# A change to a kernel

A Trainium2 kernel in raw Bass. Each change is traced through the code before it is run; then its result is given, and at the end why.

## The inputs

From the reference program:

~~~python
kernel_name = 'mk_gnn_resnorm_d4_gnn_r64_3ea19b'
~~~

The reference program's inputs, by name, type and shape:

~~~text
x: float32 [100000, 64]
src: int32 [50000]
dst: int32 [50000]
edge_attr_16: float32 [50000, 16]
L0_gnn_W: float32 [64, 64]
L0_gnn_c: float32 [1]
L1_gnn_W1_1: float32 [64, 64]
L1_gnn_W2_1: float32 [64, 64]
L1_gnn_W1_2: float32 [64, 64]
L1_gnn_W2_2: float32 [64, 64]
L2_gnn_W: float32 [64, 256]
L2_gnn_att_src: float32 [1, 4, 64]
L2_gnn_att_dst: float32 [1, 4, 64]
L2_gnn_bias: float32 [64]
L3_gnn_W: float32 [64, 64]
L3_gnn_a: float32 [144, 1]
~~~

## The kernel

This version passes the check below. Parts that the changes do not touch are left out, as marked.

~~~python
import itertools
import math
from contextlib import ExitStack
import concourse.bass as bass
from concourse import mybir
F32 = mybir.dt.float32
I32 = mybir.dt.int32
BF16 = mybir.dt.bfloat16
F16 = mybir.dt.float16
ALU = mybir.AluOpType
ACT = mybir.ActivationFunctionType
AX = mybir.AxisListType
# ... lines 13 to 32 left out
LAST_E = E - P * ROW_E
IN_E = ROW_E + 1
J = 8
T = TILES
NCH = T // J
RUN_STEPS = " ".join(f"run{j} head{(j - 1) % J}" for j in range(J))
LEVELS = 16
COLS = (1 << LEVELS) // P
IN_COLS = 9
# ... lines 42 to 47 stand in the diff
        self.n = i * unroll + r
        self.slot = r % unroll
        self.k = i + r // unroll
def stages(eng, count, unroll, skew, body, tail=0):
    def single(n):
        body(*[Chunk(0, n - s, unroll) if 0 <= n - s < count else None for s in range(skew + 1)])
    first = skew + unroll
    for n in range(first):
        single(n)
    loops = (count - first - tail) // unroll
    with eng.Fori(0, loops) as i:
        for u in range(unroll):
            body(*[Chunk(i, first + u - s, unroll) for s in range(skew + 1)])
    for n in range(first + loops * unroll, count + skew):
        single(n)
# ... lines 63 to 81 left out
    def after(self, n, q=0):
# ... lines 83 to 456 left out
def place(nc, g, x, sem):
    ctx = ExitStack()
    with ctx:
# ... lines 460 to 471 left out
        with nc.Block() as block:
            @block.sync
            def _(sp):
                def body(c0, c1, c2):
                    if c0:
                        h = c0.slot
                        if not (isinstance(c0.n, int) and c0.n < 4):
                            sp.wait_ge(shifted.sem, shifted.after(c0.n - 4, "centre"))
                            sp.nop(nofuse=True)
                        if isinstance(c0.n, int) and c0.n == CH - 1:
                            sp.dma_start(flat(xin[0:TAIL, h, :, :]), x[(CH - 1) * NODES:N, :]
                                         .rearrange("(p j) k -> p (j k)", j=GROUP)).then_inc(loaded[h], 16)
                        else:
                            sp.dma_start(flat(xin[:, h, :, :]), chunk_rows(x, c0.n, D)).then_inc(loaded[h], 16)
                    if c2:
                        sp.wait_ge(shifted.sem, shifted.after(c2.n, "shift"))
                        sp.nop(nofuse=True)
                        sp.wait_ge(tailed.sem, tailed.after(c2.n, "tails"))
                        sp.nop(nofuse=True)
                        sp.dma_start(chunk_rows(g.T0, c2.n, D + 4), flat(row[:, c2.slot, :, :])).then_inc(stored[c2.slot], 16)
                stages(sp, CH, 4, 2, body, tail=1)
# ... lines 493 to 495 left out
            def _(a):
                def body(c0, c1, c2, c3):
                    if c2:
                        n, h = c2.n, c2.slot
                        a.wait_ge(spread.sem, spread.after(n, "inverse"))
                        rooted.done(a.activation(small[:, h, 3, :], small[:, h, 2, :], ACT.Sqrt), "root")
                    if c1:
                        n, h, b = c1.n, c1.slot, c1.slot % 2
                        a.wait_ge(stored[h], c1.k * 16)
                        for i, name in enumerate(("nh2", "s1", "zs", "ez")):
                            last = a.activation(row[:, h, :, D + i:D + i + 1], per_node(name, n), ACT.Copy)
                        tailed.done(last, "tails")
                        a.wait_ge(shifted.sem, shifted.after(n, "centre"))
                        if not (isinstance(n, int) and n < 2):
                            a.wait_ge(spread.sem, spread.after(n - 2, "sum"))
                        squared.done(a.activation(squares[:, b, :, :], centred[:, h, :, :], ACT.Square), "squares")
                    if c3:
                        n, h = c3.n, c3.slot
                        a.wait_ge(ones, 1)
                        a.wait_ge(scaled.sem, scaled.after(n, "x1"))
                        a.dma_start(chunk_rows(g.X1, n, D + 1), flat(x1[:, h, :, :])).then_inc(x1_stored[h], 16)
                stages(a, CH, 4, 3, body)
# ... lines 518 to 520 left out
            def _(v):
                v.memset(x1[:, :, :, D:], 1.0).then_inc(ones, 1)
                def body(c0, c1, c2, c3):
                    if c1:
                        n, h = c1.n, c1.slot
                        v.wait_ge(loaded[h], (c1.k + 1) * 16)
                        v.wait_ge(stored[h], c1.k * 16)
                        shifted.done(v.tensor_tensor(row[:, h, :, 0:D], xin[:, h, :, :], per_node("shift", n).to_broadcast([P, GROUP, D]), ALU.add), "shift")
                        if not (isinstance(n, int) and n < 4):
                            v.wait_ge(scaled.sem, scaled.after(n - 4, "x1"))
                        shifted.done(v.tensor_tensor(centred[:, h, :, :], xin[:, h, :, :], per_node("centre", n).to_broadcast([P, GROUP, D]), ALU.add), "centre")
                    if c2:
                        n, h, b = c2.n, c2.slot, c2.slot % 2
                        v.wait_ge(squared.sem, squared.after(n, "squares"))
                        spread.done(v.tensor_reduce(small[:, h, 0, :], squares[:, b, :, :], AX.X, ALU.add), "sum")
                        v.wait_ge(spread.sem, spread.after(n, "sum"))
                        spread.done(v.tensor_scalar(small[:, h, 1, :], small[:, h, 0, :], 1.0 / D, LN_EPS, ALU.mult, ALU.add), "var")
                        v.wait_ge(spread.sem, spread.after(n, "var"))
                        spread.done(v.reciprocal(small[:, h, 2, :], small[:, h, 1, :]), "inverse")
                    if c3:
                        n, h = c3.n, c3.slot
                        v.wait_ge(rooted.sem, rooted.after(n, "root"))
                        v.wait_ge(x1_stored[h], c3.k * 16)
                        scaled.done(v.tensor_tensor(x1[:, h, :, 0:D], centred[:, h, :, :], per(small[:, h, 3, :]), ALU.mult), "x1")
                stages(v, CH, 4, 3, body)
# ... lines 546 to 565 left out
def sort_edges(nc, g, src, dst, l3_a, attr, x, sem):
# ... lines 567 to 569 left out
    with whole:
        words = whole.enter_context(nc.sbuf_tensor("sort_words", [P, ORDERS, 3, COLS], F32))
        ctx = ExitStack()
        with ctx:
# ... lines 574 to 611 left out
            with nc.Block() as block:
                @block.sync
                def _(sp):
# ... lines 615 to 623 left out
                    def body(c0):
                        if c0:
                            h = c0.slot
                            if not (isinstance(c0.n, int) and c0.n < 4):
                                sp.wait_ge(turn_pe.sem, turn_pe.after(c0.n - 4))
                                sp.nop(nofuse=True)
                            if isinstance(c0.n, int) and c0.n == CH - 1:
                                sp.dma_start(flat(xin[0:TAIL, h, :, :]), x[(CH - 1) * NODES:N, :]
                                             .rearrange("(p j) k -> p (j k)", j=GROUP)).then_inc(x_loaded[h], 16)
                            else:
                                sp.dma_start(flat(xin[:, h, :, :]), chunk_rows(x, c0.n, D)).then_inc(x_loaded[h], 16)
                    stages(sp, CH, 4, 0, body, tail=1)
# ... lines 636 to 798 left out
                        if 4 <= n <= CH + 3:
                            sums_out(n - 4)
                        if n in turns:
                            land(1, turns[n])
                        spare_copy(1, n)
                        if n < CH:
                            x_rows(n)
        sem.clear()
        lay_out_edges(nc, g, words, sem)
# ... lines 808 to 814 stand in the diff
    TOP = WSTATE - H
    RING = 4
    SKEW = {"heads": 7, "edge": 5}[kind]
    ctx = ExitStack()
    with ctx:
        def sb(label, shape, dt=F32):
            return ctx.enter_context(nc.sbuf_tensor(f"{name}_{label}", shape, dt))
        def ps(label, shape):
            return ctx.enter_context(nc.psum_tensor(f"{name}_{label}", shape, F32))
# ... lines 824 to 876 left out
        gathered, flagged, filed = (sem.quad(f"{name}_{x}") for x in ("gathered", "flagged", "filed"))
# ... lines 878 to 884 left out
        with nc.Block() as block:
            @block.sync
            def _(sp):
                if kind == "heads":
# ... lines 889 to 913 left out
                    stages(sp, NCH, RING, SKEW, rows)
                    for h in range(RING):
                        sp.wait_ge(x3_kept[h], len(range(h, NCH, RING)) * 16)
                if kind == "edge":
# ... lines 918 to 926 left out
                    stages(sp, NCH, RING, 2, own_rows)
            @block.gpsimd
            def _(gp):
                gp.wait_ge(set_up, 1)
                def body(*c):
                    gather, scatter = c[0], c[-1]
                    if gather:
                        n, h, k = gather.n, gather.slot, gather.k
                        if not (isinstance(n, int) and n < RING):
# ... lines 936 to 941 stand in the diff
                    if scatter:
                        n, h, k = scatter.n, scatter.slot, scatter.k
                        if kind == "heads":
                            gp.wait_ge(row_done.sem, row_done.after(n))
                            gp.wait_ge(row_copied.sem, row_copied.after(n))
                        else:
                            gp.wait_ge(sums_dve.sem, sums_dve.after(n, "a0"))
# ... lines 949 to 954 stand in the diff
                                                  bounds_check=NP - 1, oob_is_err=False).then_inc(filed[h], 16)
                unrolled(NCH, SKEW, body)
                if kind == "heads":
                    for h in range(RING):
                        gp.wait_ge(sums_kept[h], len(range(h, NCH, RING)) * 16)
                    gp.indirect_dma_start(out=head[:, :], out_offset=None, in_=g.SUMS[:, :],
                                          in_offset=bass.IndirectOffsetOnAxis(ap=g.head_at[s][:, :], axis=0)).then_inc(head_back, 16)
                for h in range(RING):
                    gp.wait_ge(filed[h], len(range(h, NCH, RING)) * 16 * J)
# ... lines 964 to 975 left out
            def _(v):
# ... lines 977 to 1021 left out
                def loop_logs(c, count):
# ... lines 1023 to 1027 left out
                    if count == J:
                        v.wait_ge(x3_loaded[h], (c.k + 1) * 16)
                        v.wait_ge(acc.sem, acc.after(n, summed))
                        v.wait_ge(filed[h], c.k * 16 * J)
                    else:
                        v.wait_ge(filed[h], len(range(h, NCH, RING)) * 16 * J)
# ... lines 1034 to 1079 left out
                def x3_rows(c, count):
                    n, h, b = c.n, c.slot, c.slot % 2
                    if count == J:
                        v.wait_ge(filed[h], c.k * 16 * J)
                        v.wait_ge(x3_kept[h], c.k * 16)
                    else:
                        v.wait_ge(filed[h], len(range(h, NCH, RING)) * 16 * J)
# ... lines 1087 to 1090 left out
                        v.wait_ge(x3_turn.sem, x3_turn.after(n - 2))
                    x3_made.done(v.tensor_tensor(x3_c[:, b, 0:count, :], y[:, b, 0:count, :],
                                                 small[:, 3, 0:count].unsqueeze(2).to_broadcast([P, count, D]), ALU.mult))
                def closing(c):
                    v.wait_ge(x3_product.sem, x3_product.after(c.n))
                    if not (isinstance(c.n, int) and c.n == NCH):
                        v.tensor_copy(g.own_d[:, bass.ds(c.n * J, J), 0], x3_scores[:, :, 0])
                    row_done.done(v.tensor_copy(row[:, c.slot, :, 0:2], x3_scores[:, :, :]))
                def scores(c):
# ... lines 1100 to 1106 stand in the diff
                        need(dve, "s1")
                        dve.done(v.tensor_tensor(tmp[:, 1, :, 0], tmp[:, 0, :, 0], g.contrib[s][:, bass.ds(n * J, J)], ALU.add), "s2")
                        need(dve, "s2")
                        dve.done(v.scalar_tensor_tensor(out=score[:, b, :, 0], in0=tmp[:, 1, :, 0], scalar=SLOPE, in1=tmp[:, 1, :, 0],
                                                        op0=ALU.mult, op1=ALU.max), "score")
                    else:
                        dve.done(v.tensor_tensor(tmp[:, 0, :, :], ot[:, :, 4:8], g.own_a[:, bass.ds(n * J, J), :], ALU.add), "sadd")
                        need(dve, "sadd")
                        dve.done(v.scalar_tensor_tensor(out=score[:, b, :, :], in0=tmp[:, 0, :, :], scalar=SLOPE, in1=tmp[:, 0, :, :],
# ... lines 1116 to 1241 left out
                stages(v, NCH, RING, SKEW, body)
# ... lines 1243 to 1308 left out
            def _(a):
                a.wait_ge(set_up, 1)
                def body(*c):
                    attending, end = c[1], c[3]
                    if kind == "heads" and c[6]:
                        x3_copy(c[6])
                    if kind == "heads" and c[5]:
                        roots(c[5], J)
                    if kind == "heads" and end:
                        spread_shares(end)
                    if kind == "heads" and c[4]:
                        turned_rows(c[4], J)
                    if kind == "heads" and end:
                        loop_products(end, J)
                    if kind == "heads" and c[4]:
                        squares_of(c[4], J)
                    if kind == "edge" and c[3]:
                        n, h = c[3].n, c[3].slot
                        a.wait_ge(filed[h], c[3].k * 16 * J)
                        a.wait_ge(x3_loaded[h], (c[3].k + 1) * 16)
                        own_rows(c[3], J)
                    if attending:
                        attend(attending)
# ... lines 1332 to 1377 left out
                stages(a, NCH, RING, SKEW, body)
# ... lines 1379 to 1383 left out
                if kind == "edge":
                    a.wait_ge(set_up, 3)
                    a.wait_ge(filed[FIX.slot], len(range(FIX.slot, NCH, RING)) * 16 * J)
# ... lines 1387 to 1396 left out
            def _(t):
                t.wait_ge(set_up, 1)
                def body(*c):
                    if kind == "heads":
                        if c[6]:
                            turn_x3(c[6])
                        if c[4]:
                            convolved(c[4], J)
                        if c[6]:
                            score_x3(c[6])
                        if c[3]:
                            turn(c[3])
# ... lines 1409 to 1443 left out
                stages(t, NCH, RING, SKEW, body)
# ... lines 1445 to 1476 left out
def attend_edges0(nc, g, sem):
    name, s, RING, SKEW = "e0", 0, 4, 7
    W, COUNT, TOP, WSTATE = D + 4, D + 1, D + 2, D + 3
    NH2, S1, ZS, EZ = range(D, D + 4)
    ctx = ExitStack()
    with ctx:
# ... lines 1483 to 1506 left out
        gathered, filed = (sem.quad(f"{name}_{q}") for q in ("gathered", "filed"))
# ... lines 1508 to 1525 left out
        with nc.Block() as block:
            @block.gpsimd
            def _(gp):
                gp.wait_ge(set_up, 1)
                def body(*c):
                    if c[0]:
                        n, h, k = c[0].n, c[0].slot, c[0].k
                        if begun(c[0], RING):
# ... lines 1534 to 1542 stand in the diff
                    if c[7]:
                        n, h, k = c[7].n, c[7].slot, c[7].k
                        gp.wait_ge(x1_made.sem, x1_made.after(n))
# ... lines 1546 to 1551 stand in the diff
                                                  bounds_check=NP - 1, oob_is_err=False).then_inc(filed[h], 16)
                unrolled(NCH, SKEW, body)
                gp.wait_ge(acc.sem, acc.after(NCH - RING, "weights"))
                gp.indirect_dma_start(out=mine[:, FIX.slot, 0, :], out_offset=None, in_=g.T0[:, :],
                                      in_offset=bass.IndirectOffsetOnAxis(ap=g.index[s][:, 0, T:], axis=0)).then_inc(own_row, 16)
                for h in range(RING):
                    gp.wait_ge(filed[h], len(range(h, NCH, RING)) * 16 * J)
                gp.wait_ge(x1_made.sem, x1_made.after(NCH))
                gp.wait_ge(rooted.sem, rooted.after(NCH, "rstd"))
# ... lines 1561 to 1566 left out
            def _(v):
# ... lines 1568 to 1604 left out
                def products(c):
# ... lines 1606 to 1616 left out
                    v.wait_ge(gathered[h], (c.k + 1) * 32 * J)
# ... lines 1618 to 1795 left out
                def x1_rows(c, count):
                    n, h, b = c.n, c.slot, c.slot % 2
                    if count == J:
                        v.wait_ge(filed[h], c.k * 16 * J)
                    else:
                        v.wait_ge(filed[h], len(range(h, NCH, RING)) * 16 * J)
# ... lines 1802 to 1804 left out
                stages(v, NCH, RING, SKEW, body)
# ... lines 1806 to 1842 left out
            def _(a):
# ... lines 1844 to 1886 left out
                def rows_copied(c):
                    n, h = c.n, c.slot
                    a.wait_ge(gathered[h], (c.k + 1) * 32 * J)
# ... lines 1890 to 1934 left out
                def roots(c, count):
                    n, h, b = c.n, c.slot, c.slot % 2
                    a.wait_ge(filed[h], (c.k if count == J else len(range(h, NCH, RING))) * 16 * J)
# ... lines 1938 to 1941 left out
                stages(a, NCH, RING, SKEW, body)
# ... lines 1943 to 1957 left out
            def _(t):
                t.wait_ge(set_up, 1)
                def body(*c):
                    if c[1]:
                        n, b = c[1].n, c[1].slot % 2
                        for q, rows in enumerate((own_x[:, c[1].slot, :, :], other_x[:, :, :])):
                            t.wait_ge(copied.sem, copied.after(n, q))
                            if begun(c[1], 1):
                                t.wait_ge(evac.sem, evac.after(n - 1, q))
                            for i in range(J // 2):
                                last = t.transpose(turned[q][:, i, :], rows[:, 2 * i:2 * i + 2, :].rearrange("p a d -> p (a d)"), g.ident[:, :])
                            turn.done(last)
                        for q, (tile, out) in enumerate(((own_t, own_y), (other_t, other_y[b]))):
                            t.wait_ge(evac.sem, evac.after(n, q))
                            if q == 0 and begun(c[1], 1):
                                t.wait_ge(own_kept.sem, own_kept.after(n - 1))
                            if q == 1 and begun(c[1], 2):
                                t.wait_ge(acc.sem, acc.after(n - 2, "pay"))
                            for i in range(J // 2):
                                last = t.matmul(out[:, 2 * i:2 * i + 2, :].rearrange("p a k -> p (a k)"), lhsT=tile[:, i, :],
                                                rhs=g.w00_pair[:, :, :].rearrange("p a k -> p (a k)"), start=True, stop=True)
                            product.done(last)
                stages(t, NCH, RING, SKEW, body)
# ... lines 1981 to 1989 left out
def convolve_edges1(nc, g, sem):
    name, s, W, RING, SKEW = "e1", 1, D + 1, 4, 4
    ctx = ExitStack()
    with ctx:
# ... lines 1994 to 2017 left out
        gathered, kept, xh_stored, g2_kept = (sem.quad(f"{name}_{q}") for q in ("gathered", "kept", "xh_stored", "g2_kept"))
        x1_loaded, row_stored = sem.quad(f"{name}_x1_loaded"), sem.pair(f"{name}_row_stored")
        g2_stored, b2_stored = sem.pair(f"{name}_g2_stored"), sem.pair(f"{name}_b2_stored")
        reloaded, filed = (sem.quad(f"{name}_{q}") for q in ("reloaded", "filed"))
# ... lines 2022 to 2032 left out
        with nc.Block() as block:
            @block.sync
            def _(sp):
# ... lines 2036 to 2066 left out
                stages(sp, NCH, RING, SKEW, body)
# ... lines 2068 to 2074 left out
                def reload(c0, c1):
                    if c0:
                        n, h = c0.n, c0.slot
                        sp.wait_ge(filed[h], c0.k * 16 * J)
                        sp.nop(nofuse=True)
                        sp.dma_start(flat(g2_slot[:, h, :, :]), slot_rows(g.G2S, n)).then_inc(reloaded[h], 16)
                stages(sp, NCH, RING, 1, reload)
            @block.gpsimd
            def _(gp):
                gp.wait_ge(set_up, 1)
                def gather(c0, *_):
                    if c0:
                        n, h, k = c0.n, c0.slot, c0.k
                        if begun(c0, RING):
                            gp.wait_ge(sums.sem, sums.after(n - RING, "u1"))
# ... lines 2090 to 2098 stand in the diff
                unrolled(NCH, 0, gather)
                gp.wait_ge(sums.sem, sums.after(NCH - RING, "u1"))
                gp.wait_ge(x_copied.sem, x_copied.after(NCH - RING))
                gp.indirect_dma_start(out=mine[:, FIX.slot, 0, :], out_offset=None, in_=g.X1[:, :],
                                      in_offset=bass.IndirectOffsetOnAxis(ap=g.index[s][:, 0, T:], axis=0)).then_inc(own_row, 16)
                for b in range(2):
                    gp.wait_ge(g2_stored[b], len(range(b, NCH, 2)) * 16)
                def scatter(c0, c1):
                    if c1:
                        n, h, k = c1.n, c1.slot, c1.k
# ... lines 2109 to 2114 stand in the diff
                                                  bounds_check=NP - 1, oob_is_err=False).then_inc(filed[h], 16)
                unrolled(NCH, 1, scatter)
                for h in range(RING):
                    gp.wait_ge(filed[h], len(range(h, NCH, RING)) * 16 * J)
                gp.wait_ge(g2_made.sem, g2_made.after(NCH))
                gp.indirect_dma_start(out=g.G2[:, :],
                                      out_offset=bass.IndirectOffsetOnAxis(ap=g.index[s][:, 2, T:], axis=0),
                                      in_=fix_g2[:, 0, :], in_offset=None,
                                      bounds_check=NP - 1, oob_is_err=False).then_inc(closed, 16)
                gp.wait_ge(closed, 16)
            @block.vector
            def _(v):
                v.memset(pay[:, :, D:W], 1.0)
                v.memset(head[:, :], 0.0)
# ... lines 2129 to 2135 stand in the diff
                    if c1:
                        running_sums(c1)
                        v.wait_ge(acc.sem, acc.after(c1.n, f"run{J - 1}"))
                        degrees(c1, J)
                    if c2:
                        node_g2(c2)
                    if c3:
                        node_x2(c3)
                    if c2:
# ... lines 2145 to 2154 left out
                def running_sums(c):
# ... lines 2156 to 2163 left out
                    v.wait_ge(gathered[h], (k + 1) * 32 * J)
# ... lines 2165 to 2241 left out
                        v.wait_ge(row_stored[b], (c.k * 2 + h // 2) * 16)
                    for i in range(2):
                        part = heads[i][:, :, :, :].rearrange("p q a k -> p (q a) k")
                        v.tensor_copy(row[:, b, q, 4 * i:4 * i + 4, 0:8], part[:, :, 0:8])
                        step = v.tensor_tensor(b2[:, b, q, 4 * i:4 * i + 4, :], x2_c[:, b, q, 4 * i:4 * i + 4, :], part[:, :, 8:], ALU.add)
                    b_made.done(step)
                def node_bias(c):
                    n, b = c.n, c.slot % 2
# ... lines 2250 to 2256 stand in the diff
                v.wait_ge(carry, 1)
                v.wait_ge(sums.sem, sums.after(NCH - 1, "u1"))
                v.tensor_tensor(state[:, FIX.slot, 0, :], head[:, :], carried[:, :], ALU.add).then_inc(set_up, 1)
                v.wait_ge(own_row, 16)
                v.tensor_copy(g.rso[:, T:], mine[:, FIX.slot, 0, D:]).then_inc(set_up, 1)
                v.wait_ge(set_up, 4)
                degrees(FIX, 1)
                both_parts(FIX, 1)
# ... lines 2265 to 2267 left out
            def _(a):
# ... lines 2269 to 2332 left out
                def copy_x(c, count):
                    n, h = c.n, c.slot
                    a.wait_ge(xh_stored[h], c.k * 16)
                    a.wait_ge(gathered[h], (c.k + 1) * 32 * J)
# ... lines 2337 to 2348 left out
                stages(a, NCH, RING, SKEW, body)
# ... lines 2350 to 2360 left out
            def _(t):
# ... lines 2362 to 2434 left out
                stages(t, NCH, RING, SKEW, body)
                t.wait_ge(acc.sem, acc.after(NCH - 1, f"run{J - 1}"))
                t.matmul(carried[:, :], lhsT=g.link[s][:, :], rhs=state[:, (NCH - 1) % RING, J - 1, :], start=True, stop=True).then_inc(carry, 1)
                slot_turns(FIX, NCH + SKEW, 1)
                slot_products(FIX, NCH + SKEW)
    sem.clear()
def convolve_edges2(nc, g, sem):
    name, s, RING, SKEW = "e2", 1, 4, 6
    ctx = ExitStack()
    with ctx:
# ... lines 2445 to 2462 left out
        gathered, filed = (sem.quad(f"{name}_{q}") for q in ("gathered", "filed"))
# ... lines 2464 to 2477 left out
        with nc.Block() as block:
            @block.sync
            def _(sp):
# ... lines 2481 to 2510 left out
                stages(sp, NCH, RING, SKEW, body)
# ... lines 2512 to 2516 left out
                    sp.wait_ge(x2_kept[h], len(range(h, NCH, RING)) * 16)
            @block.gpsimd
            def _(gp):
                gp.wait_ge(set_up, 1)
                def body(*c):
                    if c[0]:
                        n, h, k = c[0].n, c[0].slot, c[0].k
                        if begun(c[0], RING):
# ... lines 2525 to 2530 stand in the diff
                    if c[6]:
                        n, h, k = c[6].n, c[6].slot, c[6].k
                        gp.wait_ge(close.sem, close.after(n, "row"))
# ... lines 2534 to 2539 stand in the diff
                                                  bounds_check=NP - 1, oob_is_err=False).then_inc(filed[h], 16)
                unrolled(NCH, SKEW, body)
                for h in range(RING):
                    gp.wait_ge(filed[h], len(range(h, NCH, RING)) * 16 * J)
                gp.wait_ge(close.sem, close.after(NCH, "b2"))
                gp.wait_ge(row_copied.sem, row_copied.after(NCH))
                gp.indirect_dma_start(out=g.X2[:, :],
                                      out_offset=bass.IndirectOffsetOnAxis(ap=g.index[s][:, 2, T:], axis=0),
# ... lines 2548 to 2551 left out
            def _(v):
# ... lines 2553 to 2557 left out
                def body(*c):
                    if c[4]:
                        norm(c[4], J)
                    if c[2]:
                        node_norm(c[2])
                    if c[1]:
                        running_sums(c[1])
                    if c[4]:
                        x2_rows(c[4], J)
                    if c[2]:
                        node_x3(c[2])
                        both_parts(c[2], J)
                    if c[3]:
                        node_scores(c[3])
                        n, h = c[3].n, c[3].slot
                        y_rows(c[3], J, xh[:, h, :, 0:D])
                    if c[5]:
                        closing(c[5], J)
                def running_sums(c):
# ... lines 2577 to 2584 left out
                    v.wait_ge(gathered[h], (k + 1) * 16 * J)
# ... lines 2586 to 2629 left out
                def x2_rows(c, count):
                    n, h, b = c.n, c.slot, c.slot % 2
                    v.wait_ge(x2_kept[h], (c.k if count == J else len(range(h, NCH, RING))) * 16)
                    if count == J:
                        v.wait_ge(filed[h], c.k * 16 * J)
                    else:
                        v.wait_ge(filed[h], len(range(h, NCH, RING)) * 16 * J)
# ... lines 2637 to 2691 left out
                stages(v, NCH, RING, SKEW, body)
# ... lines 2693 to 2710 left out
            def _(a):
# ... lines 2712 to 2791 left out
                stages(a, NCH, RING, SKEW, body)
# ... lines 2793 to 2800 left out
            def _(t):
# ... lines 2802 to 2839 left out
                def body(*c):
                    n = round_of(c)
                    if c[3]:
                        t.wait_ge(x3_made.sem, x3_made.after(c[3].n))
                        for q in range(2):
                            free(n, 1, 3 + q)
                            turn_pairs(t4, q, x3_c[:, c[3].slot % 2, q, :, :])
                        turn_both(c[3], n, J)
                    if c[5]:
                        turn_x2(c[5], n)
                    if c[3]:
                        if begun(c[3], 1):
                            t.wait_ge(n_done.sem, n_done.after(c[3].n - 1, "row"))
                        for q in range(2):
                            t.wait_ge(evac.sem, evac.after(n, q))
                            for i in range(GROUP // 2):
                                last = t.matmul(scores[:, q, 2 * i:2 * i + 2, :].rearrange("p a k -> p (a k)"), lhsT=x3_t[:, q, i, :],
                                                rhs=g.a3_pair[:, :, :].rearrange("p a k -> p (a k)"), start=True, stop=True)
                            m4.done(last)
                        slot_products(c[3], n)
                    if c[5]:
                        head_products(c[5], n)
                stages(t, NCH, RING, SKEW, body)
                t.wait_ge(acc.sem, acc.after(NCH - 1, f"run{J - 1}"))
                t.matmul(carried[:, :], lhsT=g.link[s][:, :], rhs=state[:, (NCH - 1) % RING, J - 1, :], start=True, stop=True).then_inc(carry, 1)
                turn_both(FIX, NCH + SKEW, 1)
                slot_products(FIX, NCH + SKEW)
                turn_x2(FIX, NCH + SKEW)
                head_products(FIX, NCH + SKEW)
    sem.clear()
def own_scores(nc, g, name, s, own, heads, sem):
    ctx = ExitStack()
    with ctx:
# ... lines 2873 to 2876 left out
        tail = ctx.enter_context(nc.psum_tensor(f"{name}_tail", [P, heads + 1], F32))
# ... lines 2878 to 2907 left out
def finish_edges(nc, g, out_rows, sem):
    name, s, RING, SKEW = "e4s", 0, 4, 6
    W = D + 2
    ctx = ExitStack()
    with ctx:
# ... lines 2913 to 2933 left out
        gathered, xa_loaded = (sem.quad(f"{name}_{q}") for q in ("gathered", "xa_loaded"))
        out_kept, reloaded, filed = (sem.quad(f"{name}_{q}") for q in ("out_kept", "reloaded", "filed"))
# ... lines 2936 to 2955 left out
        with nc.Block() as block:
            @block.sync
            def _(sp):
# ... lines 2959 to 2980 left out
                stages(sp, NCH, RING, SKEW, body, tail=1)
                for h in range(RING):
                    sp.wait_ge(out_kept[h], len(range(h, NCH, RING)) * 16)
                def reload(c0, c1):
                    if c0:
                        n, h = c0.n, c0.slot
                        sp.wait_ge(filed[h], c0.k * 16 * J)
                        sp.nop(nofuse=True)
                        sp.dma_start(flat(out[:, h, :, :]), slot_rows(g.OUTS, n)).then_inc(reloaded[h], 16)
                stages(sp, NCH, RING, 1, reload)
            @block.gpsimd
            def _(gp):
                gp.wait_ge(set_up, 1)
                def gather(c0):
                    n, h, k = c0.n, c0.slot, c0.k
                    if begun(c0, RING):
                        gp.wait_ge(sums_dve.sem, sums_dve.after(n - RING, "q1"))
# ... lines 2998 to 3006 stand in the diff
                unrolled(NCH, 0, gather)
                gp.wait_ge(sums_dve.sem, sums_dve.after(NCH - RING, "q1"))
                gp.wait_ge(kept_act.sem, kept_act.after(NCH - RING))
                gp.indirect_dma_start(out=mine[:, FIX.slot, 0, :], out_offset=None, in_=g.XA[:, :],
                                      in_offset=bass.IndirectOffsetOnAxis(ap=g.index[s][:, 0, T:], axis=0)).then_inc(own_row, 16)
                gp.wait_ge(n_stored[0], (len(range(0, NCH, 2)) + 1) * 16)
                gp.wait_ge(n_stored[1], len(range(1, NCH, 2)) * 16)
                def scatter(c0, c1):
                    if c1:
                        n, h, k = c1.n, c1.slot, c1.k
# ... lines 3017 to 3022 stand in the diff
                                                  bounds_check=N - 1, oob_is_err=False).then_inc(filed[h], 16)
                unrolled(NCH, 1, scatter)
                for h in range(RING):
                    gp.wait_ge(filed[h], len(range(h, NCH, RING)) * 16 * J)
                gp.wait_ge(set_up, 3)
                gp.indirect_dma_start(out=out_rows[:, :],
                                      out_offset=bass.IndirectOffsetOnAxis(ap=g.index[s][:, 2, T:], axis=0),
                                      in_=fixed[:, 0:D], in_offset=None,
                                      bounds_check=N - 1, oob_is_err=False).then_inc(closed, 16)
                gp.wait_ge(closed, 16)
            @block.vector
            def _(v):
                v.memset(top[:, RING - 1, :], NEG)
                v.memset(head[:, :], 0.0)
# ... lines 3037 to 3043 stand in the diff
                        node_norm(c[4])
                    if c[3]:
                        v.wait_ge(acc.sem, acc.after(c[3].n, f"run{J - 1}"))
                        close_logs(c[3], J)
                    if c[2]:
                        pay_out(c[2])
                    if c[1]:
                        scores(c[1])
# ... lines 3052 to 3068 left out
                def scores(c):
# ... lines 3070 to 3072 left out
                    v.wait_ge(gathered[h], (c.k + 1) * 32 * J)
# ... lines 3074 to 3207 left out
                    n_square_sum.done(v.tensor_reduce(n_small[:, 0, :], nodes_of(n_squares[:, :, :, :]), AX.X, ALU.add), "sum")
                    need("sum")
                    n_square_sum.done(v.tensor_scalar(n_small[:, 1, :], n_small[:, 0, :], 1.0 / D, LN_EPS, ALU.mult, ALU.add), "var")
                    need("var")
                    n_square_sum.done(v.reciprocal(n_small[:, 2, :], n_small[:, 1, :]), "inverse")
                def node_out(c):
                    n, h, b = c.n, c.slot, c.slot % 2
                    v.wait_ge(n_rooted.sem, n_rooted.after(n))
# ... lines 3216 to 3222 stand in the diff
                v.copy_predicated(head[:, :], first[:, LAST, J - 1:].to_broadcast([P, W]), end_state).then_inc(set_up, 1)
                v.wait_ge(set_up, 2)
                fix_dve.done(v.tensor_scalar(diag[:, :], g.ident[:, :], end_state[:, D + 1:], None, ALU.mult), "diag")
                need(fix_pe, "spread")
                fix_dve.done(v.tensor_tensor(rises[:, :], spread[:, :], g.pen_fix[s][:, :], ALU.add), "high")
                need(fix_dve, "high")
                fix_dve.done(v.tensor_reduce(fix[:, 0:1], rises[:, :], AX.X, ALU.max), "reach")
                need(fix_dve, "reach")
# ... lines 3231 to 3248 left out
            def _(a):
# ... lines 3250 to 3288 left out
                def keep(c, count):
                    n, h, b = c.n, c.slot, c.slot % 2
                    if count == J:
                        a.wait_ge(gathered[h], (c.k + 1) * 32 * J)
# ... lines 3293 to 3315 left out
                stages(a, NCH, RING, SKEW, body)
# ... lines 3317 to 3327 left out
            def _(pe):
# ... lines 3329 to 3371 left out
                stages(pe, NCH, RING, SKEW, body)
# ... lines 3373 to 3462 left out
~~~

## The check

Each version is built for the chip and then run in the instruction-level simulator with its race detector on. The run must end, and the outputs must be finite and agree with the reference within bounds. A version can fail by a data race, a semaphore race, a deadlock, NaN or inf, wrong values, a read of memory that it has not written, or a refusal by the build. The simulator fills memory that was never written with NaN and refuses most reads of bytes that still belong to an earlier tile.

## Change 1, to the kernel above

~~~diff
--- before.py
+++ after.py
@@ -42,6 +42,7 @@
 EPS, CLIP, LN_EPS, SLOPE = 1e-15, 0.98, 1e-5, 0.2
 NEG = -1e30
 ORDERS, STATS = 2, 5
+LEAD = 3
 assert (N - (CH - 1) * NODES) % GROUP == 0 and EC == CH and EDGES == COLS and COLS == 1 << IN_COLS and T == J * NCH and CH == 2 * NCH
 class Chunk:
     def __init__(self, i, r, unroll):
@@ -808,7 +809,6 @@
 def attend_edges(nc, g, name, s, kind, others, target, sem):
     H = HEADS if kind == "heads" else 1
     WOWN = D + 8
-    LANDED = 16 * J
     WOTHER = {"heads": D + 8, "edge": D + 2}[kind]
     WACC = H * D
     WSTATE = WACC + 2 * H
@@ -936,6 +936,8 @@
                             gp.wait_ge(acc.sem, acc.after(n - RING, "pay"))
                         gp.nop(nofuse=True)
                         for j in range(J):
+                            if j >= LEAD:
+                                gp.wait_ge(gathered[h], k * 16 * J + 16 * (j - LEAD + 1))
                             gp.indirect_dma_start(out=other[:, h, j, :], out_offset=None, in_=others[:, :],
                                                   in_offset=bass.IndirectOffsetOnAxis(ap=index_of(g, s, 1, n, j), axis=0)
                                                   ).then_inc(gathered[h], 16)
@@ -949,6 +951,8 @@
                             gp.wait_ge(rows_copied.sem, rows_copied.after(n))
                         gp.nop(nofuse=True)
                         for j in range(J):
+                            if j >= LEAD:
+                                gp.wait_ge(filed[h], k * 16 * J + 16 * (j - LEAD + 1))
                             gp.indirect_dma_start(out=target[:, :],
                                                   out_offset=bass.IndirectOffsetOnAxis(ap=index_of(g, s, 2, n, j), axis=0),
                                                   in_=row[:, h, j, :] if kind == "heads" else sent[:, h, j, :], in_offset=None,
@@ -1100,7 +1104,7 @@
                     n, h, k, b = c.n, c.slot, c.k, c.slot % 2
                     def need(engine, step):
                         v.wait_ge(engine.sem, engine.after(n, step))
-                    v.wait_ge(gathered[h], (k + 1) * LANDED)
+                    v.wait_ge(gathered[h], (k + 1) * 16 * J)
                     ot = other[:, h, :, :]
                     if kind == "edge":
                         dve.done(v.tensor_tensor(tmp[:, 0, :, 0], ot[:, :, 1], g.own_d[:, bass.ds(n * J, J), 0], ALU.add), "s1")
@@ -1534,9 +1538,13 @@
                             gp.wait_ge(acc.sem, acc.after(n - RING, "weights"))
                         gp.nop(nofuse=True)
                         for j in range(J):
+                            if 2 * j >= LEAD:
+                                gp.wait_ge(gathered[h], k * 32 * J + 16 * (2 * j - LEAD + 1))
                             gp.indirect_dma_start(out=mine[:, h, j, :], out_offset=None, in_=g.T0[:, :],
                                                   in_offset=bass.IndirectOffsetOnAxis(ap=index_of(g, s, 0, n, j), axis=0)
                                                   ).then_inc(gathered[h], 16)
+                            if 2 * j + 1 >= LEAD:
+                                gp.wait_ge(gathered[h], k * 32 * J + 16 * (2 * j + 1 - LEAD + 1))
                             gp.indirect_dma_start(out=other[:, h, j, :], out_offset=None, in_=g.T0[:, :],
                                                   in_offset=bass.IndirectOffsetOnAxis(ap=index_of(g, s, 1, n, j), axis=0)
                                                   ).then_inc(gathered[h], 16)
@@ -1546,6 +1554,8 @@
                         gp.wait_ge(rooted.sem, rooted.after(n, "rstd"))
                         gp.nop(nofuse=True)
                         for j in range(J):
+                            if j >= LEAD:
+                                gp.wait_ge(filed[h], k * 16 * J + 16 * (j - LEAD + 1))
                             gp.indirect_dma_start(out=g.X1[:, :],
                                                   out_offset=bass.IndirectOffsetOnAxis(ap=index_of(g, s, 2, n, j), axis=0),
                                                   in_=row[:, h, j, :], in_offset=None,
@@ -2090,9 +2100,13 @@
                             gp.wait_ge(x_copied.sem, x_copied.after(n - RING))
                         gp.nop(nofuse=True)
                         for j in range(J):
+                            if 2 * j >= LEAD:
+                                gp.wait_ge(gathered[h], k * 32 * J + 16 * (2 * j - LEAD + 1))
                             gp.indirect_dma_start(out=mine[:, h, j, :], out_offset=None, in_=g.X1[:, :],
                                                   in_offset=bass.IndirectOffsetOnAxis(ap=index_of(g, s, 0, n, j), axis=0)
                                                   ).then_inc(gathered[h], 16)
+                            if 2 * j + 1 >= LEAD:
+                                gp.wait_ge(gathered[h], k * 32 * J + 16 * (2 * j + 1 - LEAD + 1))
                             gp.indirect_dma_start(out=got[:, h, j, :], out_offset=None, in_=g.X1[:, :],
                                                   in_offset=bass.IndirectOffsetOnAxis(ap=index_of(g, s, 1, n, j), axis=0)
                                                   ).then_inc(gathered[h], 16)
@@ -2109,6 +2123,8 @@
                         gp.wait_ge(reloaded[h], (k + 1) * 16)
                         gp.nop(nofuse=True)
                         for j in range(J):
+                            if j >= LEAD:
+                                gp.wait_ge(filed[h], k * 16 * J + 16 * (j - LEAD + 1))
                             gp.indirect_dma_start(out=g.G2[:, :],
                                                   out_offset=bass.IndirectOffsetOnAxis(ap=index_of(g, s, 2, n, j), axis=0),
                                                   in_=g2_slot[:, h, j, :], in_offset=None,
@@ -2129,7 +2145,7 @@
                 v.memset(first[:, :, :], 0)
                 v.memset(state[:, RING - 1, :, :], 0.0).then_inc(set_up, 1)
                 v.wait_ge(set_up, 1)
-                def body(ahead, *c):
+                def body(*c):
                     c0, c1, c2, c3, c4 = c
                     if c3:
                         node_spread(c3)
@@ -2250,7 +2266,7 @@
                     v.wait_ge(b_made.sem, b_made.after(n, 1))
                     rows = both_flat(b2[:, b, :, :, :])
                     b2_done.done(v.tensor_tensor(rows, rows, g.bias[:, :].unsqueeze(1).to_broadcast([P, 2 * GROUP, D]), ALU.add))
-                stages(v, NCH, RING, SKEW + 1, body)
+                stages(v, NCH, RING, SKEW, body)
                 last = (NCH - 1) % RING
                 v.copy_predicated(head[:, :], first[:, last, J - 1:].to_broadcast([P, W]), state[:, last, J - 1, :]).then_inc(set_up, 1)
                 v.wait_ge(set_up, 2)
@@ -2525,6 +2541,8 @@
                             gp.wait_ge(acc.sem, acc.after(n - RING, f"run{J - 1}"))
                         gp.nop(nofuse=True)
                         for j in range(J):
+                            if j >= LEAD:
+                                gp.wait_ge(gathered[h], k * 16 * J + 16 * (j - LEAD + 1))
                             gp.indirect_dma_start(out=got[:, h, j, :], out_offset=None, in_=g.G2[:, :],
                                                   in_offset=bass.IndirectOffsetOnAxis(ap=index_of(g, s, 1, n, j), axis=0)
                                                   ).then_inc(gathered[h], 16)
@@ -2534,6 +2552,8 @@
                         gp.wait_ge(row_copied.sem, row_copied.after(n))
                         gp.nop(nofuse=True)
                         for j in range(J):
+                            if j >= LEAD:
+                                gp.wait_ge(filed[h], k * 16 * J + 16 * (j - LEAD + 1))
                             gp.indirect_dma_start(out=g.X2[:, :],
                                                   out_offset=bass.IndirectOffsetOnAxis(ap=index_of(g, s, 2, n, j), axis=0),
                                                   in_=row[:, h, j, :], in_offset=None,
@@ -2998,9 +3018,13 @@
                         gp.wait_ge(kept_act.sem, kept_act.after(n - RING))
                     gp.nop(nofuse=True)
                     for j in range(J):
+                        if 2 * j >= LEAD:
+                            gp.wait_ge(gathered[h], k * 32 * J + 16 * (2 * j - LEAD + 1))
                         gp.indirect_dma_start(out=mine[:, h, j, :], out_offset=None, in_=g.XA[:, :],
                                               in_offset=bass.IndirectOffsetOnAxis(ap=index_of(g, s, 0, n, j), axis=0)
                                               ).then_inc(gathered[h], 16)
+                        if 2 * j + 1 >= LEAD:
+                            gp.wait_ge(gathered[h], k * 32 * J + 16 * (2 * j + 1 - LEAD + 1))
                         gp.indirect_dma_start(out=other[:, h, j, :], out_offset=None, in_=g.X3[:, :],
                                               in_offset=bass.IndirectOffsetOnAxis(ap=index_of(g, s, 1, n, j), axis=0)
                                               ).then_inc(gathered[h], 16)
@@ -3017,6 +3041,8 @@
                         gp.wait_ge(reloaded[h], (k + 1) * 16)
                         gp.nop(nofuse=True)
                         for j in range(J):
+                            if j >= LEAD:
+                                gp.wait_ge(filed[h], k * 16 * J + 16 * (j - LEAD + 1))
                             gp.indirect_dma_start(out=out_rows[:, :],
                                                   out_offset=bass.IndirectOffsetOnAxis(ap=index_of(g, s, 2, n, j), axis=0),
                                                   in_=out[:, h, j, :], in_offset=None,
@@ -3037,7 +3063,7 @@
                 v.memset(first[:, :, :], 0)
                 v.memset(state[:, RING - 1, :, :], 0.0).then_inc(set_up, 1)
                 v.wait_ge(set_up, 1)
-                def body(ahead, *c):
+                def body(*c):
                     if c[5]:
                         norm(c[5], J)
                     if c[4]:
@@ -3216,7 +3242,7 @@
                     v.wait_ge(n_stored[b], (c.k * 2 + h // 2) * 16)
                     n_out_made.done(v.tensor_tensor(nodes_of(n_out[:, b, :, :, :]), nodes_of(n_y[:, :, :, :]),
                                                     n_small[:, 3, :].unsqueeze(2).to_broadcast([P, G2, D]), ALU.mult))
-                stages(v, NCH, RING, SKEW + 1, body)
+                stages(v, NCH, RING, SKEW, body)
                 def need(engine, step):
                     v.wait_ge(engine.sem, engine.after(0, step))
                 end_state = state[:, LAST, J - 1, :]
~~~

### Trace

1. Hunks in order.
- `LEAD = 3` is added as a module constant.
- `LANDED = 16 * J` goes, and its one printed use becomes `(k + 1) * 16 * J`.
- In `attend_edges`, `gp` gains waits on `gathered[h]` and `filed[h]` inside the `j` loops.
- `attend_edges0` gains the same on `gathered[h]` (two DMAs per `j`) and `filed[h]`.
- `convolve_edges1` gains the same on `gathered[h]` and `filed[h]`, and its vector `body` loses `ahead` while `SKEW + 1` becomes `SKEW`.
- `convolve_edges2` gains waits on `gathered[h]` and `filed[h]`.
- `finish_edges` gains both waits and loses `ahead` on the vector engine.
No buffer, shape or index changes.

2. `LANDED`. With J = 8 it was 128, and the new expression `(k + 1) * 16 * J` gives 128, 256, and so on. The parameter list and the printed body show no other use; parts of the function are left out. The value is the same.

3. `ahead` in `convolve_edges1`. With SKEW = 4, `stages(v, NCH, RING, SKEW + 1, body)` called `body` with 6 chunks, the first unused; `c0` was Chunk n-1. Now it gets 5 chunks, and `c0, c1, c2, c3, c4 = c` unpacks five. Is a piece of work moved relative to another on the vector queue? Old trip n ran c0 = n-1, c1 = n-2; new trip n-1 runs the same set. Old trip 0 had only None apart from `ahead`. The instruction order is therefore the same list, and only the point where the `Fori` starts differs: `first` was 5 + 4 = 9 and is now 8, which is again the same work index. Slots follow `r % unroll` and `first + u - s`, so chunk n keeps its slot and its `k`. This closes by that count.

4. `ahead` in `finish_edges`. SKEW = 6, so 7 chunks arrive now. The printed body uses `c[1]` to `c[5]`, with the same meaning as before because `ahead` was stripped off. The same count holds: the order is unchanged.

5. Can the new gather waits deadlock? For `attend_edges`, chunk 0 slot 0, k = 0: j = 0, 1, 2 issue with no wait. At j = 3 the wait is `0 + 16 * (3 - 3 + 1)` = 16; j = 4 waits for 32; j = 7 waits for 80. Before j = 3 three DMAs have been issued, able to give 48; before j = 7 seven, able to give 112. Each value is reachable by DMAs already issued. At k = 1 the base is 128 and j = 3 waits for 144. The earlier 128 are present, since `acc.after(n - RING, "pay")` precedes the gather and the vector engine waited for `gathered[h]` at 128 in `scores`. There is no hang here.

6. Paired gathers in `attend_edges0`. With `2 * j >= LEAD`, j = 2 has index 4 and waits for `16 * (4 - 3 + 1)` = 32; the other DMA of j = 1 has index 3 and waits for 16. The last, index 15, waits for 208 when 15 DMAs worth 240 have been issued. The base is `k * 32 * J` = 256k, matching `(c.k + 1) * 32 * J` of the readers. Reachable as well.

7. Which increments can meet the wait for 16? At j = 3 of step 5, DMAs 0, 1 and 2 are all in flight, each with `.then_inc(gathered[h], 16)` on one semaphore, and nothing waits between them. The intended meaning is that DMA 0 has landed. Is DMA 0 ordered before DMA 1? Both are SWDGE DMAs from GpSimd. The Trainium skill's DMA page says that the 16 engines finish independently, that two DMAs through the same engine are not ordered in their writes, and that nothing orders DMAs across engines. It also warns directly that two in-flight DMAs sharing one semaphore can let a wait for an intermediate multiple of 16 pass on the later one's increments. So the value 16 may come from DMA 1 or 2, or from a mix of them.

8. Does something make this wait harmless to the check? No data is read behind it: the next instruction is only DMA j, which writes `other[:, h, j, :]`, a separate piece. Readers still wait for the full 128. The memory contents therefore stay ordered, and no data race or wrong value follows. But the check also watches semaphores: a wait that different increments can meet is itself a failure, regardless of what is protected.

9. Did the earlier code hold waits of this kind? The printed readers wait for `(k + 1) * 16 * J`, or `(k + 1) * 32 * J` for paired gathers, where every increment issued so far is needed, so no choice among increments exists. `stored`, `loaded`, `x1_stored` and `reloaded` are per slot, one DMA outstanding each. `n_stored` is waited on at totals. The printed code gives no case of a partial count over several DMAs in flight, so the new waits differ in kind.

10. Scatter waits. In `attend_edges`, at j = 3 `filed[h]` waits for `k * 128 + 16`, with three scatters in flight: the same form. `convolve_edges1`, `convolve_edges2` and `finish_edges` repeat it on both semaphores. In `convolve_edges1` the base for `filed[h]` at k is secured by `reload`, which waits for `c0.k * 16 * J` first.

11. Legality. `k * 16 * J + 16 * (...)` is the same kind of expression as `(k + 1) * 16`, which `gp` already takes in `scatter`. `LEAD` is a module name defined before use. A wait directly before `indirect_dma_start`, without a nop, also stands in the closing lines after `unrolled`. Nothing there points to a refusal.

12. Weighing. The `ahead` and `LANDED` edits leave the order and values as they were. The throttle waits are reachable, so a hang is unlikely, and data remain covered by full-count waits. What remains is a partial wait over up to three concurrent increments of one semaphore, in the first gather of the first edge pass that runs, on every schedule. The forecast is a semaphore race; a pass stays possible only if the checker treats one GpSimd queue's completions as ordered.

Verdict before the run: it fails with a semaphore race (chance of passing: 22 in 100).

### Result

The version failed with a semaphore race.

~~~text
SemaphoreRace: Pool (I-8142) waits for semaphore $100 e0_gathered0 >= 16, which can be met by Pool (I-8133) (incremented it to 16) and also by Pool (I-8139) (incremented it to 48): on hardware the wait may pass after either.
~~~

## Trying a fix

Step 7 found this fault: in `attend_edges0`, `e0_gathered0 >= 16` is issued with three gathers in flight, and I-8133 or I-8139 may meet it. A throttle wait here is sound if it counts every DMA issued so far on its semaphore. Step 10 names the scatters and other passes; all twelve waits are mended.

~~~diff
--- before.py
+++ after.py
@@ -937,6 +937,6 @@
                         gp.nop(nofuse=True)
                         for j in range(J):
-                            if j >= LEAD:
-                                gp.wait_ge(gathered[h], k * 16 * J + 16 * (j - LEAD + 1))
+                            if j and j % LEAD == 0:
+                                gp.wait_ge(gathered[h], k * 16 * J + 16 * j)
                             gp.indirect_dma_start(out=other[:, h, j, :], out_offset=None, in_=others[:, :],
                                                   in_offset=bass.IndirectOffsetOnAxis(ap=index_of(g, s, 1, n, j), axis=0)
@@ -952,6 +952,6 @@
                         gp.nop(nofuse=True)
                         for j in range(J):
-                            if j >= LEAD:
-                                gp.wait_ge(filed[h], k * 16 * J + 16 * (j - LEAD + 1))
+                            if j and j % LEAD == 0:
+                                gp.wait_ge(filed[h], k * 16 * J + 16 * j)
                             gp.indirect_dma_start(out=target[:, :],
                                                   out_offset=bass.IndirectOffsetOnAxis(ap=index_of(g, s, 2, n, j), axis=0),
@@ -1539,11 +1539,11 @@
                         gp.nop(nofuse=True)
                         for j in range(J):
-                            if 2 * j >= LEAD:
-                                gp.wait_ge(gathered[h], k * 32 * J + 16 * (2 * j - LEAD + 1))
+                            if j and 2 * j % LEAD == 0:
+                                gp.wait_ge(gathered[h], k * 32 * J + 16 * (2 * j))
                             gp.indirect_dma_start(out=mine[:, h, j, :], out_offset=None, in_=g.T0[:, :],
                                                   in_offset=bass.IndirectOffsetOnAxis(ap=index_of(g, s, 0, n, j), axis=0)
                                                   ).then_inc(gathered[h], 16)
-                            if 2 * j + 1 >= LEAD:
-                                gp.wait_ge(gathered[h], k * 32 * J + 16 * (2 * j + 1 - LEAD + 1))
+                            if (2 * j + 1) % LEAD == 0:
+                                gp.wait_ge(gathered[h], k * 32 * J + 16 * (2 * j + 1))
                             gp.indirect_dma_start(out=other[:, h, j, :], out_offset=None, in_=g.T0[:, :],
                                                   in_offset=bass.IndirectOffsetOnAxis(ap=index_of(g, s, 1, n, j), axis=0)
@@ -1555,6 +1555,6 @@
                         gp.nop(nofuse=True)
                         for j in range(J):
-                            if j >= LEAD:
-                                gp.wait_ge(filed[h], k * 16 * J + 16 * (j - LEAD + 1))
+                            if j and j % LEAD == 0:
+                                gp.wait_ge(filed[h], k * 16 * J + 16 * j)
                             gp.indirect_dma_start(out=g.X1[:, :],
                                                   out_offset=bass.IndirectOffsetOnAxis(ap=index_of(g, s, 2, n, j), axis=0),
@@ -2101,11 +2101,11 @@
                         gp.nop(nofuse=True)
                         for j in range(J):
-                            if 2 * j >= LEAD:
-                                gp.wait_ge(gathered[h], k * 32 * J + 16 * (2 * j - LEAD + 1))
+                            if j and 2 * j % LEAD == 0:
+                                gp.wait_ge(gathered[h], k * 32 * J + 16 * (2 * j))
                             gp.indirect_dma_start(out=mine[:, h, j, :], out_offset=None, in_=g.X1[:, :],
                                                   in_offset=bass.IndirectOffsetOnAxis(ap=index_of(g, s, 0, n, j), axis=0)
                                                   ).then_inc(gathered[h], 16)
-                            if 2 * j + 1 >= LEAD:
-                                gp.wait_ge(gathered[h], k * 32 * J + 16 * (2 * j + 1 - LEAD + 1))
+                            if (2 * j + 1) % LEAD == 0:
+                                gp.wait_ge(gathered[h], k * 32 * J + 16 * (2 * j + 1))
                             gp.indirect_dma_start(out=got[:, h, j, :], out_offset=None, in_=g.X1[:, :],
                                                   in_offset=bass.IndirectOffsetOnAxis(ap=index_of(g, s, 1, n, j), axis=0)
@@ -2124,6 +2124,6 @@
                         gp.nop(nofuse=True)
                         for j in range(J):
-                            if j >= LEAD:
-                                gp.wait_ge(filed[h], k * 16 * J + 16 * (j - LEAD + 1))
+                            if j and j % LEAD == 0:
+                                gp.wait_ge(filed[h], k * 16 * J + 16 * j)
                             gp.indirect_dma_start(out=g.G2[:, :],
                                                   out_offset=bass.IndirectOffsetOnAxis(ap=index_of(g, s, 2, n, j), axis=0),
@@ -2542,6 +2542,6 @@
                         gp.nop(nofuse=True)
                         for j in range(J):
-                            if j >= LEAD:
-                                gp.wait_ge(gathered[h], k * 16 * J + 16 * (j - LEAD + 1))
+                            if j and j % LEAD == 0:
+                                gp.wait_ge(gathered[h], k * 16 * J + 16 * j)
                             gp.indirect_dma_start(out=got[:, h, j, :], out_offset=None, in_=g.G2[:, :],
                                                   in_offset=bass.IndirectOffsetOnAxis(ap=index_of(g, s, 1, n, j), axis=0)
@@ -2553,6 +2553,6 @@
                         gp.nop(nofuse=True)
                         for j in range(J):
-                            if j >= LEAD:
-                                gp.wait_ge(filed[h], k * 16 * J + 16 * (j - LEAD + 1))
+                            if j and j % LEAD == 0:
+                                gp.wait_ge(filed[h], k * 16 * J + 16 * j)
                             gp.indirect_dma_start(out=g.X2[:, :],
                                                   out_offset=bass.IndirectOffsetOnAxis(ap=index_of(g, s, 2, n, j), axis=0),
@@ -3019,11 +3019,11 @@
                     gp.nop(nofuse=True)
                     for j in range(J):
-                        if 2 * j >= LEAD:
-                            gp.wait_ge(gathered[h], k * 32 * J + 16 * (2 * j - LEAD + 1))
+                        if j and 2 * j % LEAD == 0:
+                            gp.wait_ge(gathered[h], k * 32 * J + 16 * (2 * j))
                         gp.indirect_dma_start(out=mine[:, h, j, :], out_offset=None, in_=g.XA[:, :],
                                               in_offset=bass.IndirectOffsetOnAxis(ap=index_of(g, s, 0, n, j), axis=0)
                                               ).then_inc(gathered[h], 16)
-                        if 2 * j + 1 >= LEAD:
-                            gp.wait_ge(gathered[h], k * 32 * J + 16 * (2 * j + 1 - LEAD + 1))
+                        if (2 * j + 1) % LEAD == 0:
+                            gp.wait_ge(gathered[h], k * 32 * J + 16 * (2 * j + 1))
                         gp.indirect_dma_start(out=other[:, h, j, :], out_offset=None, in_=g.X3[:, :],
                                               in_offset=bass.IndirectOffsetOnAxis(ap=index_of(g, s, 1, n, j), axis=0)
@@ -3042,6 +3042,6 @@
                         gp.nop(nofuse=True)
                         for j in range(J):
-                            if j >= LEAD:
-                                gp.wait_ge(filed[h], k * 16 * J + 16 * (j - LEAD + 1))
+                            if j and j % LEAD == 0:
+                                gp.wait_ge(filed[h], k * 16 * J + 16 * j)
                             gp.indirect_dma_start(out=out_rows[:, :],
                                                   out_offset=bass.IndirectOffsetOnAxis(ap=index_of(g, s, 2, n, j), axis=0),
~~~

Each wait now stands after every third DMA of a chunk and asks for the sum of all increments issued on that semaphore, so no smaller set can meet it, and later increments follow the wait on `gp`. At most `LEAD` of a chunk's DMAs remain in flight. All counts are reachable. The remaining risk is that the race hid a fault of the shorter vector skew, should a left-out line depend on where its loop ends. Chance of passing: 88 in 100.

The patched version passed the check.

The run confirms that the check accepts waits for every increment issued so far on the semaphore, together with the rest of the change; the patched version was not run on a chip. The patch cures the fault. It gives up a sliding window: after three DMAs all must land before the next is issued. The sentence "all twelve waits are mended" before the run is miscounted: thirteen waits were patched. No run tested a single hunk alone.

## Why change 1 failed

A wait for at least a count is sound when every increment that it does not count is ordered after the wait, or after the increments that it counts. The gathers already issued here are ordered in neither way, so where a smaller set of them suffices, different DMAs can meet the wait. The ground is the Trainium skill's DMA page, as step 7 gives it.

Before the change the gathers ran with no wait between them, and the printed readers wait for the whole count, `(c.k + 1) * 32 * J`, which needs every increment issued so far. On a chip the early pass would probably do no harm (not run), because the wait only throttles the next gather into a different piece of `other`, and the kernel before the change issues that gather without it.

The trace in hindsight. The forecast was right. Step 7 decided it, with step 6 supplying the numbers of the failing place.

Step 3, "only the point where the `Fori` starts differs", is more than the printed lines show: the start falls on the same work (9 against 8, one trip shifted), while the loop count, (NCH - 9) // 4 against (NCH - 8) // 4, differs if NCH is a multiple of 4, and its value is not printed. Work order stays the same.

Step 9, "`n_stored` is waited on at totals", is loose: the vector engine also waits for `(c.k * 2 + h // 2) * 16`, which is the total of the stores before its own chunk, not the final one.

Step 5's base of 128 rested on left-out lines between `scores` and "pay". The `ahead` and `LANDED` edits remain in the patched version, so the check accepts them.

To carry over. When a throttle wait is added inside a loop of DMAs that share one semaphore, compare its value with the sum of all increments already issued. If the value is smaller, ask whether each increment left over is ordered after the wait or after the increments that it counts. Where one is ordered after neither, as with DMAs in flight together, different DMAs can meet the wait and the checker refuses it, even where the wait guards no data.
